# Gated delta-rule attention, dequantised MLP, then softmax attention

A Trainium2 kernel in raw Bass, and a series of changes to it. Each change is traced through the code, then its result is given.

The printed part centres on a pipeline over 16 key-head groups (kh) and 4 batches (b). PE projects q, k, v and z some steps ahead, forms Gram blocks, merges 32-row inverse blocks up to 128 rows in `pe_merge`, solves in `pe_solve` and forms outputs in `pe_o`. ACT evacuates PSUM and applies activations, DVE runs convolution taps 1 to 3, decay scans and subtractions, Pool takes powers and small inverses, and SP moves blocks by DMA. The streams are ordered only by counted semaphores, most of whose values `at(kh, b, per, k)` computes from the head group and batch. `bU` and `bO` are the same PSUM bank, bank 7, handed between merging and output by the `og` and `u_evac` counts.

## The inputs

The reference program's inputs, by name, type and shape:

~~~text
L0_attn_hidden_states: float32 [4, 256, 256]
L0_attn_W_qkvz: float32 [256, 12288]
L0_attn_W_ba: float32 [256, 64]
L0_attn_conv_w: float32 [8192, 4]
L0_attn_dt_bias: float32 [32]
L0_attn_A_log: float32 [32]
L0_attn_norm_weight: float32 [128]
L0_attn_W_out: float32 [4096, 256]
L0_ffn_wq_gate: int32 [704, 256]
L0_ffn_s_gate: float32 [704]
L0_ffn_wq_up: int32 [704, 256]
L0_ffn_s_up: float32 [704]
L0_ffn_wq_down: int32 [256, 704]
L0_ffn_s_down: float32 [256]
L0_c: float32 [4, 256]
L0_wmod: float32 [256, 1536]
L1_attn_wq: float32 [256, 256]
L1_attn_wk: float32 [256, 256]
L1_attn_wv: float32 [256, 256]
L1_attn_wo: float32 [256, 256]
L1_ffn_factors: float32 [8, 256, 256]
L1_ffn_bias: float32 [256]
L1_c: float32 [4, 256]
L1_wmod: float32 [256, 1536]
~~~

## The kernel

This version passes the check below. Parts that the changes do not touch are left out, as marked.

~~~python
import concourse.bass as bass
from concourse import mybir
from contextlib import ExitStack
import numpy as np
F32 = mybir.dt.float32
BF16 = mybir.dt.bfloat16
F32R = mybir.dt.float32r
I32 = mybir.dt.int32
ALU = mybir.AluOpType
ACT = mybir.ActivationFunctionType
AX = mybir.AxisListType
B, T, D = 4, 256, 256
P = 128
NC = T // P
NT = B * NC
KC = D // P
NKH, R = 16, 2
NVH = NKH * R
DK = 128
CW = 2 * DK + 2 * R * DK
TAPS = 4
BLK = 32
NBLK = P // BLK
HALF = P // 2
SLOTS = NC * NBLK * B * R
HID = 704
HT = (HID + P - 1) // P
HREM = HID - (HT - 1) * P
NH1, HD = 16, 16
RANK = 8
MODS = 6
def build(nc, x_d, wqkvz_d, wba_d, convw_d, dtb_d, alog_d, nw_d, wout_d, wg_d, sg_d, wu_d, su_d, wd_d, sd_d,
# ... lines 33 to 35 left out
    def sem(name):
        if name not in sems:
            sems[name] = outer.enter_context(nc.semaphore(name))
        return sems[name]
    def wait(eng, name, value):
        if isinstance(value, int) and value <= 0:
            return
        eng.wait_ge(sem(name), value)
    class Chain:
        def __init__(self, eng, name):
            self.eng, self.name, self.n = eng, name, 0
# ... lines 47 to 50 left out
    with outer:
        def sb(name, shape, dt=F32, ctx=outer):
            return ctx.enter_context(nc.sbuf_tensor(name, shape, dt))
        bank = [outer.enter_context(nc.psum_tensor(f"bank{i}", [P, 512], F32)) for i in range(8)]
        alpha_dr = nc.dram_tensor("alpha_scratch", [NVH, B * T], F32, kind="Internal").ap()
        gates_dr = nc.dram_tensor("gates_scratch", [2 * 2, B, D], F32, kind="Internal").ap()
        blkin_dr = nc.dram_tensor("blk_in_scratch", [B, NBLK, NC, R, BLK, BLK], F32, kind="Internal").ap()
        tinv_dr, ttin_dr = (nc.dram_tensor(name, [B, NBLK, NC, R, BLK, BLK], F32, kind="Internal").ap()
# ... lines 59 to 108 left out
        def ba(which):
            return bank[2][:].rearrange("p (n x r) -> p n x r", x=2, r=R)[:, :, which, :]
        with ExitStack() as s0:
            wmod = [sb(f"wmod{l}", [P, KC, MODS * D], ctx=s0) for l in range(2)]
            cin = sb("cin", [P, 2, KC, B], ctx=s0)
# ... lines 114 to 166 left out
            def _(dve):
# ... lines 168 to 184 left out
                gc.after(nc.vector.tensor_tensor(gx[:].rearrange("p t (h r) -> p t h r", r=R), ba(1).rearrange("p (t h) r -> p t h r", t=NT),
                                                 dtb[:].rearrange("p (h r) -> p h r", r=R).unsqueeze(1).broadcast_to([P, NT, NKH, R]), ALU.add))
                nc.vector.scalar_tensor_tensor(gn[:], gx[:], -1.0, gx[:], ALU.mult, ALU.min).then_inc(sem("g_neg"), 1)
                dve.wait_ge(sem("g_act"), 1)
# ... lines 189 to 243 left out
        with ExitStack() as s1:
# ... lines 245 to 266 left out
            BP = [sb(f"BP{p}", [P, B, R, 2, T + P], ctx=s1) for p in range(2)]
# ... lines 268 to 271 left out
            U = sb("U", [P, B, NC * R, HALF], ctx=s1)
            UT = sb("UT", [P, B, NC * R, P], ctx=s1)
# ... lines 274 to 278 left out
            Y = sb("Y", [P, NC, R, DK], ctx=s1)
# ... lines 280 to 283 left out
            bQK, bG2, bV, bZ, bVT, bF, bX, bO = bank
            bG1, bOT, bU = bQK, bVT, bO
            NTS = 2 + 2 * (BLK - 1)
            def at(kh, b, per, k=0):
                return kh * (B * per) + (b * per + k)
            LEAD_QK, LEAD_GRAM, LEAD_VZ = 2 * B, 2 * B - 1, 3
            NG = NKH * B
# ... lines 291 to 293 left out
            def exists(kh, b, n):
                return not isinstance(kh, int) or 0 <= B * kh + b + n < NG
            PARTS = ((0, hh), (1, hh), (0, hl))
            def pe_qk(kh, p, b, t, lead=False):
                if t == 0:
                    if b == 0:
                        wait(nc.tensor, "wqk_split", kh + 1)
                    if lead:
                        wait(nc.tensor, "conv_qk", at(kh, b, 6))
                    else:
                        wait(nc.tensor, "bp", at(kh, b, 4))
                for k in range(KC):
                    for n, (w, h) in enumerate(PARTS):
                        last = nc.tensor.matmul(bQK[:, t * T:(t + 1) * T], wqk[p][w][:, k, t * DK:(t + 1) * DK],
                                                h[:, k, b * T:(b + 1) * T], start=(k + n == 0), stop=(k == KC - 1 and n == 2))
                if t == 1:
                    last.then_inc(sem("qk_mm"), 1)
            def pe_gram0(kh, p, b, g1=bG1):
                i = b % 2
                wait(nc.tensor, "silu_qk", at(kh, b, 1, 1))
                wait(nc.tensor, "square_qk", at(kh, b, 1, 1))
                wait(nc.tensor, "bp", at(kh, b, 4))
                nc.tensor.matmul(g1[:], sqk[i][:, 1, 0:P], sqk[i][:].rearrange("p x t -> p (x t)"), start=True, stop=True)
            def pe_gram1(kh, p, b):
                i = b % 2
                nc.tensor.matmul(bG2[:, 0:2 * P].rearrange("p (x t) -> p x t", x=2), sqk[i][:, 1, P:T], sqk[i][:, :, P:T],
                                 start=True, stop=True)
                for q in range(2):
                    for c in range(NC):
                        last = nc.tensor.matmul(bG2[:, 256 + 2 * q + c:257 + 2 * q + c], sqq[i][:, q, c * P:(c + 1) * P],
                                                ones[:, 0:1], start=True, stop=True)
                last.then_inc(sem("gram"), 1)
            def pe_v(kh, p, b, t):
                if t == 0:
                    if b == 0:
                        wait(nc.tensor, "wvz_split", kh + 1)
                    wait(nc.tensor, "conv_v", at(kh, b, 6))
                for k in range(KC):
                    for n, (w, h) in enumerate(PARTS):
                        last = nc.tensor.matmul(bV[:, t * T:(t + 1) * T], wvz[p][w][:, k, t * DK:(t + 1) * DK],
                                                h[:, k, b * T:(b + 1) * T], start=(k + n == 0), stop=(k == KC - 1 and n == 2))
                if t == 1:
                    last.then_inc(sem("v_mm"), 1)
            def pe_z(kh, p, b, c):
                if c == 0:
                    wait(nc.tensor, "silu_z", at(kh, b, 1))
                for k in range(KC):
                    for n, (w, h) in enumerate(PARTS):
                        last = nc.tensor.matmul(bZ[:, c * 256:(c + 1) * 256], h[:, k, b * T + c * P:b * T + (c + 1) * P],
                                                wvz[p][w][:, k, R * DK:2 * R * DK], start=(k + n == 0), stop=(k == KC - 1 and n == 2))
                if c == 1:
                    last.then_inc(sem("z_mm"), 1)
            def pe_vt(kh, p, b):
                wait(nc.tensor, "silu_v", at(kh, b, 1, 1))
                wait(nc.tensor, "vs", at(kh, b, 2))
                wait(nc.tensor, "ots", at(kh, b, 1, -3))
                for c in range(NC):
                    for h in range(R):
                        n = c * R + h
                        last = nc.tensor.transpose(bVT[:, n * P:(n + 1) * P], sv[b % 2][:, h, c * P:(c + 1) * P], ident)
                last.then_inc(sem("vt"), 1)
            def block_of(p, b, h, x, c, i):
                o = i * P if c == 0 else T
                return BP[p][:, b, h, x, o:o + P]
            def pe_merge(kh, p, g, stage):
                n = 2 * kh + g
                if stage == 0:
                    wait(nc.tensor, "u_zero", 1)
                    for b in (2 * g, 2 * g + 1):
                        wait(nc.tensor, f"t_in0{b}", (kh + 1) * 48)
                        wait(nc.tensor, f"t_in1{b}", (kh + 1) * 64)
                    wait(nc.tensor, "og", at(kh, g, 2))
                else:
                    wait(nc.tensor, "u_evac", n * 6 + (1, 4, 5)[stage - 1])
                for i in range(2):
                    b = 2 * g + i
                    for m in range(NC * R):
                        c, h = divmod(m, R)
                        s = i * NC * R + m
                        low = BP[p][:, b, h, 1, (T if c else 0):(T if c else 0) + P]
                        o32, o64 = slice(s * BLK, (s + 1) * BLK), slice(s * HALF, (s + 1) * HALF)
                        l1 = slice(256 + s * BLK, 256 + (s + 1) * BLK)
                        if stage == 0:
                            nc.tensor.matmul(bU[32:64, o32], low[0:32, 32:64], U[0:32, b, m, 0:32], start=True, stop=True)
                            last = nc.tensor.matmul(bU[96:128, o32], low[64:96, 96:128], U[64:96, b, m, 0:32], start=True, stop=True)
                        elif stage == 1:
                            nc.tensor.matmul(bU[0:32, l1], A1[32:64, s, :], UT[32:64, b, m, 32:64], start=True, stop=True)
                            nc.tensor.matmul(bU[64:96, l1], A1[96:128, s, :], UT[96:128, b, m, 96:128], start=True, stop=True)
                            last = nc.tensor.matmul(bU[32:64, l1], UT[32:64, b, m, 32:64], A1[32:64, s, :], start=True, stop=True)
                        elif stage == 2:
                            last = nc.tensor.matmul(bU[64:128, o64], low[0:64, 64:128], U[0:64, b, m, :], start=True, stop=True)
                        else:
                            last = nc.tensor.matmul(bU[0:64, o64], A2[64:128, s, :], UT[64:128, b, m, 64:128], start=True, stop=True)
                last.then_inc(sem("u_mm"), 1)
            def pe_solve(kh, p, b, n):
                half = bX[:, n % 2 * 256:n % 2 * 256 + 256]
                if n == 0:
                    wait(nc.tensor, "y", at(kh, b, 2))
                    wait(nc.tensor, "u_evac", (2 * kh + b // 2) * 6 + 6)
                    wait(nc.tensor, "vs", at(kh, b, 2, 2))
                elif n == 1:
                    wait(nc.tensor, "y", at(kh, b, 2, 1))
                else:
                    wait(nc.tensor, "r2", at(kh, b, 1, 1))
                for h in range(R):
                    if n == 0:
                        lhs, rhs = UT[:, b, h, :], Vs[:, b, 0, h, :]
                    elif n == 1:
                        lhs, rhs = block_of(p, b, h, 1, 0, 1), Y[:, 0, h, :]
                    else:
                        lhs, rhs = UT[:, b, R + h, :], R2[:, h, :]
                    last = nc.tensor.matmul(half[:, h * P:(h + 1) * P], lhs, rhs, start=True, stop=True)
                last.then_inc(sem("x_mm"), 1)
            def pe_o(kh, p, b, c):
                if c == 0:
                    wait(nc.tensor, "y", at(kh, b, 2, 1))
                    wait(nc.tensor, "og", at(kh, b, 2))
                    if b == 1:
                        wait(nc.tensor, "u_evac", (2 * kh + 1) * 6 + 6)
                else:
                    wait(nc.tensor, "y", at(kh, b, 2, 2))
                for h in range(R):
                    o = bO[:, (c * R + h) * P:(c * R + h + 1) * P]
                    last = nc.tensor.matmul(o, block_of(p, b, h, 0, 0, c), Y[:, 0, h, :], start=True, stop=(c == 0))
                    if c == 1:
                        last = nc.tensor.matmul(o, block_of(p, b, h, 0, 1, 1), Y[:, 1, h, :], start=False, stop=True)
                last.then_inc(sem("o"), 1)
            def pe_ot(kh, p, b):
                wait(nc.tensor, "ogn", at(kh, b, 4, 4))
                v = at(kh, b, 2, 8)
                wait(nc.tensor, "vs", min(v, 2 * NG) if isinstance(v, int) else v)
                for h in range(R):
                    for c in range(NC):
                        n = h * NC + c
                        last = nc.tensor.transpose(bOT[:, n * P:(n + 1) * P], ogn[:, c, h, :], ident)
                last.then_inc(sem("ot"), 1)
            def pe_f(kh, p, b, c):
                if c == 0:
                    wait(nc.tensor, "ots", at(kh, b, 1, 1))
                    wait(nc.tensor, "acc", at(kh, b, 1))
                    if b == 0:
                        wait(nc.tensor, "wo_scaled", kh + 1)
                for h in range(R):
                    last = nc.tensor.matmul(bF[:, c * D:(c + 1) * D], OTs[:, h, c, :], wo[p][:, h, :],
                                            start=(h == 0), stop=(h == R - 1))
                if c == 1:
                    last.then_inc(sem("f"), 1)
            def beside(kh, p, b, n):
                k2, b2 = shift(kh, b, n)
                return (k2, (p + (b + n) // B) % 2, b2) if exists(kh, b, n) else None
            def pe_step(kh, p, b):
                qk, gram, vz, vt, last = (beside(kh, p, b, n) for n in (LEAD_QK, LEAD_GRAM, LEAD_VZ, LEAD_VZ - 1, -1))
                if gram:
                    pe_gram0(*gram)
                    pe_gram1(*gram)
                if vt:
                    pe_vt(*vt)
                if vz:
                    pe_v(*vz, 0)
                if vz:
                    pe_v(*vz, 1)
                if b < 2:
                    pe_merge(kh, p, b, 0)
                if qk:
                    pe_qk(*qk, 0)
                if b < 2:
                    pe_merge(kh, p, b, 1)
                if last:
                    pe_ot(*last)
                if qk:
                    pe_qk(*qk, 1)
                if b < 2:
                    pe_merge(kh, p, b, 2)
                if last:
                    pe_f(*last, 0)
                if b < 2:
                    pe_merge(kh, p, b, 3)
                if last:
                    pe_f(*last, 1)
                pe_solve(kh, p, b, 0)
                if vz:
                    pe_z(*vz, 0)
                pe_solve(kh, p, b, 1)
                if vz:
                    pe_z(*vz, 1)
                pe_solve(kh, p, b, 2)
                pe_o(kh, p, b, 0)
                pe_o(kh, p, b, 1)
            def act_tap0(kh, p, b, name, bk, dst, first):
                wait(nc.scalar, name + "_mm", at(kh, b, 1, 1))
                wait(nc.scalar, "silu_" + name, at(kh, b, 1))
                for t in range(2):
                    nc.scalar.activation(dst[:, t, :], bk[:, t * T:(t + 1) * T], ACT.Copy,
                                         scale=cw[p][:, first + t, TAPS - 1:TAPS]).then_inc(sem("tap0_" + name), 1)
            def act_silu_qk(kh, p, b):
                wait(nc.scalar, "conv_qk", at(kh, b, 6, 6))
                wait(nc.scalar, "gram", at(kh, b, 1, -1))
                wait(nc.scalar, "square_qk", at(kh, b, 1))
                nc.scalar.activation(sqk[b % 2][:], cqk[:], ACT.Silu).then_inc(sem("silu_qk"), 1)
                wait(nc.scalar, "silu_qk", at(kh, b, 1, 1))
                nc.scalar.activation(sqq[b % 2][:], sqk[b % 2][:], ACT.Square).then_inc(sem("square_qk"), 1)
            def act_silu_z(kh, p, b):
                wait(nc.scalar, "z_mm", at(kh, b, 1, 1))
                nc.scalar.activation(zs[:, b].rearrange("p c n -> p (c n)"), bZ[:], ACT.Silu).then_inc(sem("silu_z"), 1)
            def act_silu_v(kh, p, b):
                wait(nc.scalar, "conv_v", at(kh, b, 6, 6))
                wait(nc.scalar, "vt", at(kh, b, 1, -1))
                nc.scalar.activation(sv[b % 2][:], cv[:], ACT.Silu).then_inc(sem("silu_v"), 1)
            def act_vs(kh, p, b):
                wait(nc.scalar, "vt", at(kh, b, 1, 1))
                wait(nc.scalar, "pow", at(kh, b, 1, 1))
                for c in range(NC):
                    nc.scalar.activation(Vs[:, b, c], bVT[:, c * 256:(c + 1) * 256].rearrange("p (h d) -> p h d", h=R), ACT.Copy,
                                         scale=vsc[p][:, b, 2 + c:3 + c]).then_inc(sem("vs"), 1)
            def act_y(kh, p, b, c):
                n = 0 if c == 0 else 2
                wait(nc.scalar, "x_mm", at(kh, b, 3, n + 1))
                if c == 0:
                    wait(nc.scalar, "o", at(kh, b, 2))
                nc.scalar.activation(Y[:, c], bX[:, n % 2 * 256:n % 2 * 256 + 256].rearrange("p (h d) -> p h d", h=R),
                                     ACT.Copy).then_inc(sem("y"), 1)
            def act_merge(kh, p, g, stage):
                bs = slice(2 * g, 2 * g + 2)
                wait(nc.scalar, "u_mm", (2 * kh + g) * 4 + stage + 1)
                def level1(r):
                    return bU[r, 256:512].rearrange("p (b m n) -> p b m n", b=2, m=NC * R)
                if stage == 0:
                    nc.scalar.activation(A1[:].rearrange("p s n -> p (s n)"), bU[:, 0:256], ACT.Copy, scale=-1.0).then_inc(sem("u_evac"), 1)
                elif stage == 1:
                    nc.scalar.activation(U[32:64, bs, :, 0:32], level1(slice(32, 64)), ACT.Copy).then_inc(sem("u_evac"), 1)
                    nc.scalar.activation(UT[0:32, bs, :, 32:64], level1(slice(0, 32)), ACT.Copy).then_inc(sem("u_evac"), 1)
                    nc.scalar.activation(UT[64:96, bs, :, 96:128], level1(slice(64, 96)), ACT.Copy).then_inc(sem("u_evac"), 1)
                elif stage == 2:
                    nc.scalar.activation(A2[64:128].rearrange("p s n -> p (s n)"), bU[64:128, :], ACT.Copy, scale=-1.0).then_inc(sem("u_evac"), 1)
                else:
                    nc.scalar.activation(UT[0:64, bs, :, 64:128], bU[0:64, :].rearrange("p (b m n) -> p b m n", b=2, m=NC * R),
                                         ACT.Copy).then_inc(sem("u_evac"), 1)
            def act_ss(kh, p, b):
                wait(nc.scalar, "pow", at(kh, b, 1, 7))
                for c in range(NC):
                    wait(nc.scalar, "og", at(kh, b, 2, c + 1))
                    for h in range(R):
                        n = c * R + h
                        wait(nc.scalar, "ss", at(kh, b, 4, n))
                        nc.scalar.activation(junk[:], og[b % 2][:, c, h, :], ACT.Square, accum_out=pin[b % 2][:, 4 + n:5 + n]).then_inc(sem("ss"), 1)
            def act_ogn(kh, p, b):
                wait(nc.scalar, "pow", at(kh, b, 1, 9))
                wait(nc.scalar, "ot", at(kh, b, 1))
                for c in range(NC):
                    for h in range(R):
                        n = c * R + h
                        nc.scalar.activation(ogn[:, c, h, :], og[b % 2][:, c, h, 0:DK], ACT.Copy, scale=vsc[p][:, b, 4 + n:5 + n]).then_inc(sem("ogn"), 1)
            def act_split_qk(kh, p):
                wait(nc.scalar, f"qk_in{p}", (kh - p) * 24 + 48)
                wait(nc.scalar, "qk_mm", at(kh - 1, 0, 1))
                nc.scalar.activation(wqk[p][0][:], rqk[:], ACT.Copy).then_inc(sem("wqk_high"), 1)
# ... lines 550 to 553 left out
            def act_turn(kh):
                wait(nc.scalar, "t_step", (kh + 1) * NTS)
                wait(nc.scalar, "t_out1", kh * 32)
                nc.scalar.activation(Tt[:], Tn[:].rearrange("s j i -> s i j"), ACT.Copy).then_inc(sem("t_turned"), 1)
            def act_ots(kh, p, b):
                wait(nc.scalar, "ot", at(kh, b, 1, 1))
                wait(nc.scalar, "f", at(kh, b, 1))
                nc.scalar.activation(OTs[:].rearrange("p h c t -> p (h c t)"), bOT[:], ACT.Copy).then_inc(sem("ots"), 1)
            def act_step(kh, p, b):
                qk, vz, vt, last = (beside(kh, p, b, n) for n in (LEAD_QK, LEAD_VZ, LEAD_VZ - 1, -1))
                if last:
                    act_ss(*last)
                if vt:
                    act_silu_z(*vt)
                if vt:
                    act_vs(*vt)
                if vz:
                    act_tap0(*vz, "v", bV, cv, 2)
                if b < 2:
                    act_merge(kh, p, b, 0)
                if last:
                    act_ogn(*last)
                if b < 2:
                    act_merge(kh, p, b, 1)
                if last:
                    act_ots(*last)
                if qk:
                    act_tap0(*qk, "qk", bQK, cqk, 0)
                if b < 2:
                    act_merge(kh, p, b, 2)
                if b == B - 1 and exists(kh, b, 1):
                    act_turn(kh + 1)
                if vz:
                    act_silu_v(*vz)
                if b < 2:
                    act_merge(kh, p, b, 3)
                splits(kh, p, b, act_split_qk, act_split_vz)
                act_y(kh, p, b, 0)
                if qk:
                    act_silu_qk(*qk)
                act_y(kh, p, b, 1)
            def dve_tap(kh, p, b, name, bk, dst, first, s):
                for t in range(2):
                    if s == 1:
                        wait(nc.vector, "tap0_" + name, at(kh, b, 2, 2))
                    else:
                        wait(nc.vector, "conv_" + name, at(kh, b, 6, 2 * (s - 2) + t + 1))
                    nc.vector.scalar_tensor_tensor(dst[:, t, s:T], bk[:, t * T:(t + 1) * T - s],
                                                   cw[p][:, first + t, TAPS - 1 - s:TAPS - s], dst[:, t, s:T],
                                                   ALU.mult, ALU.add).then_inc(sem("conv_" + name), 1)
            def dve_scan(kh, p, b, n):
                if b == 0 and n == 0:
                    wait(nc.vector, f"qk_in{p}", (kh - p) * 24 + 48)
                h = n % R
                wait(nc.vector, "bp", at(kh, b, 4))
                if n < R:
                    nc.vector.tensor_tensor_scan(E1[:, h, :], alb[p][:, h, b * T:(b + 1) * T], eye[:], 0.0,
                                                 ALU.mult, ALU.add).then_inc(sem("scan"), 1)
                else:
                    nc.vector.tensor_tensor_scan(E2[:, h, :], alb[p][:, h, b * T + P:(b + 1) * T], ident, 0.0,
                                                 ALU.mult, ALU.add).then_inc(sem("scan"), 1)
            def dve_split_qk(kh, p):
                wait(nc.vector, "wqk_high", kh + 1)
                nc.vector.tensor_tensor(wqk[p][1][:], rqk[:], wqk[p][0][:].bitcast(F32), ALU.subtract).then_inc(sem("wqk_split"), 1)
            def dve_split_vz(kh, p):
                wait(nc.vector, "wvz_high", kh + 1)
                nc.vector.tensor_tensor(wvz[p][1][:], rvz[:], wvz[p][0][:].bitcast(F32), ALU.subtract).then_inc(sem("wvz_split"), 1)
            def splits(kh, p, b, split_qk, split_vz):
                if b == 2 and exists(kh + 3, 0, 0):
                    split_qk(kh + 3, 1 - p)
                if b == 3 and exists(kh + 2, 0, 0):
                    split_vz(kh + 2, p)
            def dve_bet(kh, p):
                src = beta[:, :, kh * R:kh * R + R] if isinstance(kh, int) else beta[:, :, bass.ds(kh * R, R)]
                nc.vector.tensor_copy(bet[p][:], src).then_inc(sem("bet"), 1)
            def dve_wo(kh, p):
# ... lines 630 to 643 left out
            def dve_bp(kh, p, b, h, g1=bG1):
                i = b % 2
                if h == 0:
                    wait(nc.vector, "cj", at(kh, b, 1, 1))
                    wait(nc.vector, "scan", at(kh, b, 4, 4))
                nc.vector.scalar_tensor_tensor(BP[p][:, b, h, :, 0:T], g1[:].rearrange("p (x t) -> p x t", x=2), cj[i][:, 0, h:h + 1],
                                               E1[:, h, :].unsqueeze(1).broadcast_to([P, 2, T]), ALU.mult, ALU.mult).then_inc(sem("bp"), 1)
                nc.vector.scalar_tensor_tensor(BP[p][:, b, h, :, T:T + P], bG2[:, 0:2 * P].rearrange("p (x t) -> p x t", x=2), cj[i][:, 1, h:h + 1],
                                               E2[:, h, :].unsqueeze(1).broadcast_to([P, 2, P]), ALU.mult, ALU.mult).then_inc(sem("bp"), 1)
            def dve_r2(kh, p, b):
                wait(nc.vector, "x_mm", at(kh, b, 3, 2))
                nc.vector.tensor_tensor(R2[:], Vs[:, b, 1], bX[:, 256:512].rearrange("p (h d) -> p h d", h=R), ALU.subtract).then_inc(sem("r2"), 1)
            def dve_og(kh, p, b):
                for c in range(NC):
                    wait(nc.vector, "o", at(kh, b, 2, 2))
                    wait(nc.vector, "silu_z", at(kh, b, 1, 1))
                    if c == 0:
                        wait(nc.vector, "ogn", at(kh, b, 4, -4))
                    nc.vector.scalar_tensor_tensor(og[b % 2][:, c, :, 0:DK], bO[:, c * 256:(c + 1) * 256].rearrange("p (h d) -> p h d", h=R),
                                                   vsc[p][:, b, c:c + 1], zs[:, b, c, :].rearrange("p (h d) -> p h d", h=R), ALU.mult, ALU.mult).then_inc(sem("og"), 1)
            def dve_acc(kh, p, b):
                wait(nc.vector, "f", at(kh, b, 1, 1))
                a = acc[:, NC * b:NC * (b + 1), :].rearrange("p c d -> p (c d)")
                wait(nc.vector, "acc", at(kh, b, 1, 1 - B))
                nc.vector.tensor_tensor(a, a, bF[:], ALU.add).then_inc(sem("acc"), 1)
            def dve_step(kh, p, b):
                qk, gram, vz, last = (beside(kh, p, b, n) for n in (LEAD_QK, LEAD_GRAM, LEAD_VZ, -1))
                def taps_qk(n):
                    if qk:
                        dve_tap(*qk, "qk", bQK, cqk, 0, n)
                def taps_v(n):
                    if vz:
                        dve_tap(*vz, "v", bV, cv, 2, n)
                if last:
                    dve_og(*last)
                if b == 0:
                    dve_wo(kh, p)
                if gram and gram[2] == 0:
                    dve_bet(gram[0], gram[1])
                if gram:
                    dve_scales(*gram)
                    dve_bp(*gram, 0)
                if gram:
                    dve_bp(*gram, 1)
                for n in range(1, TAPS):
                    taps_v(n)
                for n in range(1, TAPS):
                    taps_qk(n)
                if last:
                    dve_acc(*last)
                dve_r2(kh, p, b)
                if qk:
                    for n in range(2 * R):
                        dve_scan(*qk, n)
                splits(kh, p, b, dve_split_qk, dve_split_vz)
            def pool_pow(gram, last):
                lo, hi = (0 if gram else 4), (8 if last else 4)
                if gram:
                    kh, p, b = gram
                    wait(nc.gpsimd, "nrm", at(kh, b, 1, 1))
                if last:
                    kh, p, b = last
                    wait(nc.gpsimd, "ss", at(kh, b, 4, 4))
                    wait(nc.gpsimd, "og", at(kh, b, 2, 2))
                nc.gpsimd.tensor_tensor(vsc[p][:, b, lo:hi], pin[b % 2][:, lo:hi], npow[:, lo:hi], ALU.pow).then_inc(sem("pow"), 1)
            SPLIT = {0: (0, 0), 1: (0, 14), 2: (14, 24), 3: (24, BLK - 1)}
# ... lines 710 to 731 left out
            def pool_step(kh, p, b):
                pool_pow(beside(kh, p, b, LEAD_GRAM), beside(kh, p, b, -1))
                if kh + 1 < NKH:
                    if b == 0:
                        pool_inverse_start(kh + 1)
                    pool_inverse(kh + 1, *SPLIT[b])
            def sp_load_qk(kh):
# ... lines 739 to 742 left out
                nc.sync.dma_start(rqk[:], wqkvz_d[:, kh * CW:kh * CW + 2 * DK].rearrange("(k p) n -> p k n", p=P)).then_inc(sem(f"qk_in{p}"), 16)
                nc.sync.dma_start(cw[p][:, 0:2, :], convw_d[0:2 * NKH * P].rearrange("(x g p) s -> p x g s", x=2, p=P)[:, :, kh, :])\
                    .then_inc(sem(f"qk_in{p}"), 16)
                nc.sync.dma_start(alb[p].rearrange("p r t -> p (r t)"),
                                  alpha_dr[kh * R:(kh + 1) * R, :].rearrange("(o r) t -> o (r t)", o=1).broadcast_to([P, R * B * T]))\
                    .then_inc(sem(f"qk_in{p}"), 16)
            def sp_load_vz(kh):
# ... lines 750 to 752 left out
                nc.sync.dma_start(rvz[:], wqkvz_d[:, kh * CW + 2 * DK:(kh + 1) * CW].rearrange("(k p) n -> p k n", p=P)).then_inc(sem(f"vz_in{p}"), 16)
                nc.sync.dma_start(cw[p][:, 2:4, :], convw_d.rearrange("(g p) s -> p g s", p=P)[:, 2 * NKH + kh * R:2 * NKH + (kh + 1) * R, :])\
                    .then_inc(sem(f"vz_in{p}"), 16)
            def sp_load_wo(kh):
                wait(nc.sync, "f", at(kh - 1, 0, 1))
                nc.sync.dma_start(wo[kh % 2][:], wout_d[kh * R * DK:(kh + 1) * R * DK, :].rearrange("(h p) n -> p h n", p=DK)).then_inc(sem("wo_in"), 16)
            PER_B = SLOTS // B
            def sp_blocks_in(kh, b):
                wait(nc.sync, "bp", at(kh, b, 4, 4))
                wait(nc.sync, "blk_in", kh * 16 * B)
                for n in range(NBLK):
                    r = slice(n * BLK, (n + 1) * BLK)
                    for c in range(NC):
                        i = (T if c else 0) + n * BLK
                        nc.sync.dma_start(blkin_dr[b, n, c].rearrange("h j i -> j h i"),
                                          BP[kh % 2][r, b, :, 1, i:i + BLK]).then_inc(sem(f"blk_dr{b}"), 16)
# ... lines 769 to 796 left out
            def _(sp):
# ... lines 798 to 811 left out
                sp_blocks_out(0)
                for kh in range(NKH - 1):
                    for b in range(B - 1):
                        sp_blocks_turn(kh + 1, b)
                    sp_blocks_in(kh + 1, B - 1)
                    sp_blocks_turn(kh + 1, B - 1)
                    if kh + 3 < NKH:
                        sp_load_qk(kh + 3)
                    if kh + 2 < NKH:
                        sp_load_vz(kh + 2)
                    sp_load_wo(kh + 1)
                    if kh + 2 < NKH:
                        for b in range(B - 1):
                            sp_blocks_in(kh + 2, b)
                    sp_blocks_out(kh + 1)
                sp.wait_ge(sem("scan"), 4 * NG)
                for b in range(B):
                    sp.dma_start(x[:, NC * b:NC * (b + 1), :], x_d[b].rearrange("(c p) d -> p c d", p=P)).then_inc(sem("x_in"), 16)
            def steps(one, kh, p):
                for b in range(B):
                    one(kh, p, b)
            @block.tensor
            def _(pe):
                pe.wait_ge(sem("const1"), 1)
                for g in range(LEAD_QK):
                    kh, b = divmod(g, B)
                    for t in range(2):
                        pe_qk(kh, kh, b, t, lead=True)
                    if g:
                        gk, gb = divmod(g - 1, B)
                        pe_gram0(gk, gk, gb, bX)
                        pe_gram1(gk, gk, gb)
                    if 0 <= g - B < LEAD_VZ:
                        for t in range(2):
                            pe_v(0, 0, b, t)
                        for c in range(NC):
                            pe_z(0, 0, b, c)
                        if b:
                            pe_vt(0, 0, b - 1)
                steps(pe_step, 0, 0)
                for kh in range(1, NKH):
                    steps(pe_step, kh, kh % 2)
                pe_ot(NKH - 1, 1, B - 1)
                for c in range(NC):
                    pe_f(NKH - 1, 1, B - 1, c)
            @block.scalar
            def _(act):
                act_split_qk(0, 0)
                act_split_vz(0, 0)
                for g in range(LEAD_QK):
                    kh, b = divmod(g, B)
                    if g == 2:
                        act_split_qk(1, 1)
                        act_split_vz(1, 1)
                    act_tap0(kh, kh, b, "qk", bQK, cqk, 0)
                    act_silu_qk(kh, kh, b)
                    if 0 <= g - B < LEAD_VZ:
                        act_tap0(0, 0, b, "v", bV, cv, 2)
                        if b:
                            act_silu_z(0, 0, b - 1)
                            act_vs(0, 0, b - 1)
                        act_silu_v(0, 0, b)
                act_split_qk(2, 0)
                act_turn(0)
                steps(act_step, 0, 0)
                for kh in range(1, NKH):
                    steps(act_step, kh, kh % 2)
                act_ss(NKH - 1, 1, B - 1)
                act_ogn(NKH - 1, 1, B - 1)
                act_ots(NKH - 1, 1, B - 1)
            @block.vector
            def _(dve):
                dve.wait_ge(sem("const1"), 1)
                dve.wait_ge(sem("nw_in"), 16)
                nc.vector.tensor_scalar(nw[:], nw[:], float(DK) ** 0.5, None, ALU.mult).then_inc(sem("nw_scaled"), 1)
                nc.vector.memset(bU[:], 0.0).then_inc(sem("u_zero"), 1)
                dve_split_qk(0, 0)
                dve_split_vz(0, 0)
                for g in range(LEAD_QK):
                    kh, b = divmod(g, B)
                    if g == 2:
                        dve_split_qk(1, 1)
                        dve_split_vz(1, 1)
                    if b == 0:
                        dve_bet(kh, kh)
                    for n in range(1, TAPS):
                        dve_tap(kh, kh, b, "qk", bQK, cqk, 0, n)
                    if g:
                        gk, gb = divmod(g - 1, B)
                        dve_scales(gk, gk, gb)
                        for h in range(R):
                            dve_bp(gk, gk, gb, h, bX)
                    for n in range(2 * R):
                        dve_scan(kh, kh, b, n)
                    if 0 <= g - B < LEAD_VZ:
                        for n in range(1, TAPS):
                            dve_tap(0, 0, b, "v", bV, cv, 2, n)
                dve_split_qk(2, 0)
                dve.wait_ge(sem("acc0"), 1)
                steps(dve_step, 0, 0)
                for kh in range(1, NKH):
                    steps(dve_step, kh, kh % 2)
                dve_og(NKH - 1, 1, B - 1)
                dve_acc(NKH - 1, 1, B - 1)
            @block.gpsimd
            def _(pool):
                n = 0
                for t, v in ((ones[:], 1.0), (npow[:, 0:2], -0.5), (npow[:, 2:4], 0.5), (npow[:, 4:8], -0.5),
                             (og[0][:, :, :, DK:DK + 1], (DK * DK * 1e-6) ** 0.5), (og[1][:, :, :, DK:DK + 1], (DK * DK * 1e-6) ** 0.5)):
                    nc.gpsimd.memset(t, v).then_inc(sem("const1a"), 1)
                    n += 1
                pool.wait_ge(sem("const1a"), n)
                nc.gpsimd.memset(tmp[:], 0.0).then_inc(sem("const1"), 1)
# ... lines 925 to 931 left out
                pool_inverse(0, 0, BLK - 1)
                for kh in range(NKH):
                    for b in range(B):
                        pool_step(kh, kh % 2, b)
                pool_pow(None, (NKH - 1, 1, B - 1))
        mid.close()
        gates = sb("gates", [P, 2, 2, B, D])
# ... lines 939 to 948 left out
        wn1 = sb("wn1", [P, 4, KC, D])
        with ExitStack() as s2:
            wraw = [sb(f"wraw{i}", [P, HT, D], I32, ctx=s2) for i in range(2)]
            draw = sb("draw", [P, KC, HID], I32, ctx=s2)
# ... lines 953 to 961 left out
            def rows(m):
                return P if m < HT - 1 else HREM
            @block.sync
            def _(sp):
# ... lines 966 to 978 left out
            def _(pool):
                ln_pool(pool, 1)
# ... lines 981 to 1007 left out
            def _(act):
                ln_scalar(act, 1, 0, 3, 4)
                for n in range(3 * HT):
# ... lines 1011 to 1014 left out
                    if i < 2:
                        nc.scalar.activation(wT[i][:, :, m * P:m * P + r], bk[:, 0:2 * P].rearrange("p (k r) -> p k r", k=2)[:, :, 0:r],
                                             ACT.Copy).then_inc(sem("wT"), 1)
                    else:
                        nc.scalar.activation(dT[0:r, m, :], bk[0:r, 0:D], ACT.Copy).then_inc(sem("wT"), 1)
                for n in range(2 * HT):
# ... lines 1021 to 1026 left out
            def _(pe):
                ln_tensor(pe, 1)
                for n in range(3 * HT):
                    i, m = divmod(n, HT)
                    r = rows(m)
                    pe.wait_ge(sem("deq"), 2 * HT + KC if i == 2 else n + 1)
                    wait(pe, "wT", n - 1)
                    bk = bank[2 + n % 2]
                    for k in range(KC):
                        if i < 2:
                            last = nc.tensor.transpose(bk[:, k * P:k * P + r], wnat[i][0:r, m, k * P:(k + 1) * P], ident[0:r, 0:r])
                        else:
                            last = nc.tensor.transpose(bk[0:r, k * P:(k + 1) * P], dnat[:, k, m * P:m * P + r], ident)
                    last.then_inc(sem("wtr"), 1)
# ... lines 1041 to 1065 left out
        with ExitStack() as s3:
# ... lines 1067 to 1072 left out
            VE = HD + 1
            v1 = sb("v1", [P, NT, NH1, VE], ctx=s3)
            NBUF, NBT = 8, 4
# ... lines 1076 to 1083 left out
            NBH = B * NH1
            HS = float(HD) ** -0.5
            GR = 4
            LAG_T, LAG_PV, LAG_NORM, LAG_AT, LAG_O = 4, 5, 6, 7, 9
# ... lines 1088 to 1091 left out
            def ended(n, lag):
                return (n - lag) // NH1 if n >= lag and (n - lag) % NH1 == NH1 - 1 and (n - lag) // NH1 < B else None
            def ended_before(m, lag):
                return sum(1 for b in range(B) if NH1 * b + NH1 - 1 + lag - LAG_T < m)
# ... lines 1096 to 1166 left out
            def _(act):
                for n in range(4 * KC):
                    i, k = divmod(n, KC)
                    act.wait_ge(sem("w1tr"), n + 1)
                    nc.scalar.activation(wT1[:, i, k, :], bank[2 + n % 2][:, 0:D], ACT.Copy, scale=-HS if i == 0 else 1.0).then_inc(sem("w1T"), 1)
                ln_scalar(act, 2, 1, 0, 1)
                act.wait_ge(sem("sel"), 1)
# ... lines 1174 to 1205 left out
            def _(pe):
# ... lines 1207 to 1216 left out
                for n in range(2 * 2 * KC):
                    th, i, m = n // 4, n // 2 % 2, n % 2
                    if th:
                        if i == 0 or m == 0:
                            wait(pe, "q1_act", m + 1 if i == 0 else 3)
                        if i == 0 or m == 1:
                            wait(pe, "qk1_dve", m + 1 if i == 0 else 3)
                    for k in range(KC):
                        last = nc.tensor.matmul(bank[4 + n % 4][:], wT1[:, i, k, m * P:(m + 1) * P], hT[:, k, th * 512:(th + 1) * 512],
# ... lines 1226 to 1240 left out
                def scores(n):
                    wait(pe, "masked", 2 * n)
                    for c in range(NC):
                        lo, w = (0, P) if c == 0 else (P, 2 * P)
                        for j in range(GR):
                            b, i, m, par, rg, h = head(n + j)
# ... lines 1247 to 1250 left out
                def turned(m):
                    pe.wait_ge(sem("expo"), 2 * (m + 1))
                    wait(pe, f"pt{m % 2}", m // 2)
                    if m % 2 == 0:
                        wait(pe, "res1a", ended_before(m, LAG_O))
                    else:
                        wait(pe, "atT", ended_before(m, LAG_AT))
                    for j in range(3):
# ... lines 1259 to 1313 left out
            def _(pool):
                ln_pool(pool, 3)
# ... lines 1316 to 1348 left out
_INS = ['L0_attn_hidden_states', 'L0_attn_W_qkvz', 'L0_attn_W_ba', 'L0_attn_conv_w', 'L0_attn_dt_bias', 'L0_attn_A_log',
# ... lines 1350 to 1352 left out
def kernel(**inputs):
# ... lines 1354 to 1357 left out
    for name in _INS:
        a = np.ascontiguousarray(inputs[name])
        arrays[f"in_{name}"] = a
        args.append(nc.dram_tensor(f"in_{name}", a.shape, mybir.dt.from_np(a.dtype), kind="ExternalInput").ap())
    args.append(nc.dram_tensor("out_x", (B, T, D), F32, kind="ExternalOutput").ap())
# ... lines 1363 to 1366 left out
~~~

## The check

Each version is built for the chip and then run in the instruction-level simulator with its race detector on. The run must end, and the outputs must be finite and agree with the reference within bounds. A version can fail by a data race (a PSUM bank conflict among them), a semaphore race, a deadlock, NaN or inf, wrong values, a read of memory that it has not written, or a refusal by the build. The simulator fills memory that was never written with NaN and refuses most reads of bytes that still belong to an earlier tile.

## Change 1, to the kernel above

~~~diff
--- before.py
+++ after.py
@@ -446,38 +446,57 @@
                 if gram:
                     pe_gram0(*gram)
                     pe_gram1(*gram)
+                if b == 1:
+                    pe_merge(kh, p, 1, 0)
+                if b:
+                    pe_solve(kh, p, b, 0)
                 if vt:
                     pe_vt(*vt)
+                if b == 1:
+                    pe_merge(kh, p, 1, 1)
+                if b:
+                    pe_solve(kh, p, b, 1)
                 if vz:
                     pe_v(*vz, 0)
+                if b == 1:
+                    pe_merge(kh, p, 1, 2)
                 if vz:
                     pe_v(*vz, 1)
-                if b < 2:
-                    pe_merge(kh, p, b, 0)
+                if b == 1:
+                    pe_merge(kh, p, 1, 3)
+                if b == 0:
+                    pe_merge(kh, p, 0, 0)
+                if b:
+                    pe_solve(kh, p, b, 2)
                 if qk:
                     pe_qk(*qk, 0)
-                if b < 2:
-                    pe_merge(kh, p, b, 1)
+                if b == 0:
+                    pe_merge(kh, p, 0, 1)
                 if last:
                     pe_ot(*last)
                 if qk:
                     pe_qk(*qk, 1)
-                if b < 2:
-                    pe_merge(kh, p, b, 2)
+                if b == 0:
+                    pe_merge(kh, p, 0, 2)
                 if last:
                     pe_f(*last, 0)
-                if b < 2:
-                    pe_merge(kh, p, b, 3)
+                if b == 0:
+                    pe_merge(kh, p, 0, 3)
+                else:
+                    pe_o(kh, p, b, 0)
                 if last:
                     pe_f(*last, 1)
-                pe_solve(kh, p, b, 0)
+                if b == 0:
+                    pe_solve(kh, p, b, 0)
                 if vz:
                     pe_z(*vz, 0)
-                pe_solve(kh, p, b, 1)
+                if b == 0:
+                    pe_solve(kh, p, b, 1)
                 if vz:
                     pe_z(*vz, 1)
-                pe_solve(kh, p, b, 2)
-                pe_o(kh, p, b, 0)
+                if b == 0:
+                    pe_solve(kh, p, b, 2)
+                    pe_o(kh, p, b, 0)
                 pe_o(kh, p, b, 1)
             def act_tap0(kh, p, b, name, bk, dst, first):
                 wait(nc.scalar, name + "_mm", at(kh, b, 1, 1))
@@ -563,35 +582,49 @@
                 qk, vz, vt, last = (beside(kh, p, b, n) for n in (LEAD_QK, LEAD_VZ, LEAD_VZ - 1, -1))
                 if last:
                     act_ss(*last)
+                if b == 1:
+                    act_merge(kh, p, 1, 0)
                 if vt:
                     act_silu_z(*vt)
+                if b:
+                    act_y(kh, p, b, 0)
                 if vt:
                     act_vs(*vt)
+                if b == 1:
+                    act_merge(kh, p, 1, 1)
                 if vz:
                     act_tap0(*vz, "v", bV, cv, 2)
-                if b < 2:
-                    act_merge(kh, p, b, 0)
+                if b == 1:
+                    act_merge(kh, p, 1, 2)
+                if b == 0:
+                    act_merge(kh, p, 0, 0)
                 if last:
                     act_ogn(*last)
-                if b < 2:
-                    act_merge(kh, p, b, 1)
+                if b == 1:
+                    act_merge(kh, p, 1, 3)
+                if b:
+                    act_y(kh, p, b, 1)
+                if b == 0:
+                    act_merge(kh, p, 0, 1)
                 if last:
                     act_ots(*last)
                 if qk:
                     act_tap0(*qk, "qk", bQK, cqk, 0)
-                if b < 2:
-                    act_merge(kh, p, b, 2)
+                if b == 0:
+                    act_merge(kh, p, 0, 2)
                 if b == B - 1 and exists(kh, b, 1):
                     act_turn(kh + 1)
                 if vz:
                     act_silu_v(*vz)
-                if b < 2:
-                    act_merge(kh, p, b, 3)
+                if b == 0:
+                    act_merge(kh, p, 0, 3)
                 splits(kh, p, b, act_split_qk, act_split_vz)
-                act_y(kh, p, b, 0)
+                if b == 0:
+                    act_y(kh, p, b, 0)
                 if qk:
                     act_silu_qk(*qk)
-                act_y(kh, p, b, 1)
+                if b == 0:
+                    act_y(kh, p, b, 1)
             def dve_tap(kh, p, b, name, bk, dst, first, s):
                 for t in range(2):
                     if s == 1:
@@ -683,6 +716,8 @@
                 if gram:
                     dve_scales(*gram)
                     dve_bp(*gram, 0)
+                if b:
+                    dve_r2(kh, p, b)
                 if gram:
                     dve_bp(*gram, 1)
                 for n in range(1, TAPS):
@@ -691,7 +726,8 @@
                     taps_qk(n)
                 if last:
                     dve_acc(*last)
-                dve_r2(kh, p, b)
+                if b == 0:
+                    dve_r2(kh, p, b)
                 if qk:
                     for n in range(2 * R):
                         dve_scan(*qk, n)
~~~

For b ≥ 1 the change issues pe_merge of group 1, pe_solve, act_merge, act_y, dve_r2 and the first pe_o earlier within each step, and leaves b == 0 in its old order. Two things are to be checked: whether the waits of the reordered PE, ACT and DVE streams can all be met without a cycle, and whether pe_merge writes bU only after dve_og has read bO in that bank.

In step b = 1 PE now issues merge stage 0, solve 0, stage 1, solve 1, stages 2 and 3, then solve 2, all before `pe_qk(*qk, 0)`. ACT follows the same sequence: `act_merge` 0, `act_y(kh, p, b, 0)`, `act_merge` 1 to 3, `act_y(kh, p, b, 1)`. PE's `u_evac` waits of 1, 4 and 5 past `n * 6` match ACT's 1 + 3 + 1 increments.

`dve_r2` waits for the batch's second `x_mm`, from solve 1. Ahead of solve 1, PE and ACT need from this step's DVE work only `dve_og`, the first call. `pe_qk` needs the `bp` counts of `dve_bp(*gram, 1)`, issued behind `dve_r2`, but solve 1 precedes `pe_qk`. For b = 2 and 3 the merges drop out. Every moved wait looks back, so no cycle closes.

`bU` and `bO` are bank 7. Group 1 waits `og` for 8 * kh + 2, which includes both increments of `dve_og` for batch 0. Batch 1's `pe_o` comes later and waits `u_evac` for `(2 * kh + 1) * 6 + 6`. The reads therefore end before the merge writes.

Verdict: it passes the check.

Result: the version passed the check.

## Change 2, on top of change 1

~~~diff
--- before.py
+++ after.py
@@ -358,7 +358,6 @@
             def pe_merge(kh, p, g, stage):
                 n = 2 * kh + g
                 if stage == 0:
-                    wait(nc.tensor, "u_zero", 1)
                     for b in (2 * g, 2 * g + 1):
                         wait(nc.tensor, f"t_in0{b}", (kh + 1) * 48)
                         wait(nc.tensor, f"t_in1{b}", (kh + 1) * 64)
@@ -863,6 +862,7 @@
                 sp.wait_ge(sem("scan"), 4 * NG)
                 for b in range(B):
                     sp.dma_start(x[:, NC * b:NC * (b + 1), :], x_d[b].rearrange("(c p) d -> p c d", p=P)).then_inc(sem("x_in"), 16)
+            LOOP = (1, NKH - 4)
             def steps(one, kh, p):
                 for b in range(B):
                     one(kh, p, b)
@@ -885,7 +885,10 @@
                         if b:
                             pe_vt(0, 0, b - 1)
                 steps(pe_step, 0, 0)
-                for kh in range(1, NKH):
+                with pe.Fori(*LOOP, 2) as kh:
+                    steps(pe_step, kh, 1)
+                    steps(pe_step, kh + 1, 0)
+                for kh in range(NKH - 3, NKH):
                     steps(pe_step, kh, kh % 2)
                 pe_ot(NKH - 1, 1, B - 1)
                 for c in range(NC):
@@ -910,7 +913,10 @@
                 act_split_qk(2, 0)
                 act_turn(0)
                 steps(act_step, 0, 0)
-                for kh in range(1, NKH):
+                with act.Fori(*LOOP, 2) as kh:
+                    steps(act_step, kh, 1)
+                    steps(act_step, kh + 1, 0)
+                for kh in range(NKH - 3, NKH):
                     steps(act_step, kh, kh % 2)
                 act_ss(NKH - 1, 1, B - 1)
                 act_ogn(NKH - 1, 1, B - 1)
@@ -945,7 +951,10 @@
                 dve_split_qk(2, 0)
                 dve.wait_ge(sem("acc0"), 1)
                 steps(dve_step, 0, 0)
-                for kh in range(1, NKH):
+                with dve.Fori(*LOOP, 2) as kh:
+                    steps(dve_step, kh, 1)
+                    steps(dve_step, kh + 1, 0)
+                for kh in range(NKH - 3, NKH):
                     steps(dve_step, kh, kh % 2)
                 dve_og(NKH - 1, 1, B - 1)
                 dve_acc(NKH - 1, 1, B - 1)
~~~

The change drops pe_merge's wait on u_zero and rolls head groups 1 to 12 of the PE, ACT and DVE streams into Fori loops handling two groups per pass. Two things are to be checked: whether the first pe_merge is still ordered after the memset of bU, and whether exists, beside and the wait values give the unrolled work, parities and counts when kh is a loop variable.

`nc.vector.memset(bU[:], 0.0)` stands in the DVE prologue directly before `dve_split_qk(0, 0)`. PE's first `pe_qk` waits `wqk_split` for 1, raised by that split, and its last prologue turn runs `pe_gram0` for gk = 1, gb = 2, which waits `bp` for 16 + 8 = 24. Vector instructions leave a strict FIFO queue, and dozens lie between the memset and the 24th `bp`. The first `pe_merge` sits in `steps(pe_step, 0, 0)`, after that prologue, so it follows the memset.

`Fori(1, 12, 2)` gives kh = 1, 3, 5, 7, 9, 11, so groups 1 to 12 run with parities 1 and 0; 13 to 15 stay unrolled. `exists` answers true for a loop variable. With integers it would too: indices run from 4 - 1 = 3 to 51 + 8 = 59, below 64, and `exists(kh + 3, 0, 0)` reaches 60. `at` is linear in kh, `beside` derives parity from p, and `min(v, 2 * NG)` would not bite at 108. Work and counts match the unrolled form.

Verdict: it passes the check.

Result: the version passed the check.

## Change 3, to the kernel above

~~~diff
--- before.py
+++ after.py
@@ -358,7 +358,6 @@
             def pe_merge(kh, p, g, stage):
                 n = 2 * kh + g
                 if stage == 0:
-                    wait(nc.tensor, "u_zero", 1)
                     for b in (2 * g, 2 * g + 1):
                         wait(nc.tensor, f"t_in0{b}", (kh + 1) * 48)
                         wait(nc.tensor, f"t_in1{b}", (kh + 1) * 64)
~~~

The change removes the wait on u_zero from stage 0 of pe_merge and keeps the DVE memset of bU that increments it. Two things are to be checked: whether the remaining waits on the PE stream order that memset before the first pe_merge matmul into bU, and whether act_merge stage 0 reads bU[:, 0:256] only after the memset has completed.

The memset of `bU` is issued on DVE just before `dve_split_qk(0, 0)`. In the PE prologue, `pe_qk` for kh = 0, b = 0 waits `wqk_split` for 1, which that split raises on completion. In the last turn, g = 7, `pe_gram0` for gk = 1, gb = 2 waits `bp` for 24, four increments for each of six batches. The Trainium skill's PSUM page says the VectorE queue is strict FIFO. Its VectorE page says one op in between removes a stale tail. Dozens of ops separate the memset from the 24th `bp`. `pe_merge` first runs in step (0, 0), behind these waits, so its matmuls follow the memset.

`act_merge` stage 0 waits `u_mm` for 1, attached to the last matmul of that first `pe_merge` stage. It reads `bU[:, 0:256]`; the matmuls fill partitions 32 to 63 and 96 to 127, and the memset fills the other 64. ACT therefore reads after PE, and PE wrote after DVE.

Verdict: it passes the check.

Result: the version passed the check.

## Change 4, on top of change 1

~~~diff
--- before.py
+++ after.py
@@ -358,7 +358,6 @@
             def pe_merge(kh, p, g, stage):
                 n = 2 * kh + g
                 if stage == 0:
-                    wait(nc.tensor, "u_zero", 1)
                     for b in (2 * g, 2 * g + 1):
                         wait(nc.tensor, f"t_in0{b}", (kh + 1) * 48)
                         wait(nc.tensor, f"t_in1{b}", (kh + 1) * 64)
@@ -920,7 +919,6 @@
                 dve.wait_ge(sem("const1"), 1)
                 dve.wait_ge(sem("nw_in"), 16)
                 nc.vector.tensor_scalar(nw[:], nw[:], float(DK) ** 0.5, None, ALU.mult).then_inc(sem("nw_scaled"), 1)
-                nc.vector.memset(bU[:], 0.0).then_inc(sem("u_zero"), 1)
                 dve_split_qk(0, 0)
                 dve_split_vz(0, 0)
                 for g in range(LEAD_QK):
~~~

The change removes both the DVE memset that zeroes bU and the wait on u_zero in stage 0 of pe_merge. Two things are to be checked: whether every partition of bU[:, 0:256] that act_merge stage 0 reads has been written before its first read, and whether the rows of A1 and A2 that later matmuls consume come only from rows of bU that pe_merge writes.

`pe_merge` stage 0 writes `bU[32:64, o32]` and `bU[96:128, o32]`. With s from 0 to 7 and BLK = 32 these cover columns 0 to 255, but only 64 of the 128 partitions. `act_merge` stage 0 waits `u_mm` for 1 and copies `bU[:, 0:256]`, every partition, into `A1`. The PE prologue fills `bQK`, `bX`, `bG2`, `bV`, `bZ` and `bVT`, and the first `pe_o` into this bank comes behind all four merge stages. It was the deleted memset that covered partitions 64 to 95. In step (0, 0) the first copy thus reads 32 partitions by 256 columns of bank 7 that no line has written.

Stage 1 of `pe_merge` consumes `A1[32:64, s, :]` and `A1[96:128, s, :]`, rows that stage 0 wrote. `A2[64:128]` comes from `bU[64:128, :]`, which stage 2 fills with 8 x 64 = 512 columns. The unwritten rows enter no matmul, so a chip would copy leftover bits into unused rows unharmed. The check nevertheless refuses the read itself.

Verdict: it reads memory that it has not written, or goes out of bounds.

Result: the version read memory that it had not written, or went out of bounds.

~~~text
RuntimeError: Attempt to read data for psum tensor bank7 (id: 8) accessed memory that's partially uninitialized
~~~

## Change 5, on top of change 1

~~~diff
--- before.py
+++ after.py
@@ -610,8 +610,8 @@
                     act_ots(*last)
                 if qk:
                     act_tap0(*qk, "qk", bQK, cqk, 0)
-                if b == 0:
-                    act_merge(kh, p, 0, 2)
+                if b < 2:
+                    act_merge(kh, p, b, 2)
                 if b == B - 1 and exists(kh, b, 1):
                     act_turn(kh + 1)
                 if vz:
~~~

The change widens the condition on the act_merge stage 2 call that follows act_tap0 for qk in act_step from b == 0 to b < 2, and passes b as the group. Two things are to be checked: whether the u_evac increments per group match the six that the waits assume, and whether each stage 2 evacuation is ordered against PE's writes to bU and its reads of A2.

One pass of `act_merge` over a group raises `u_evac` 1 + 3 + 1 + 1 = 6 times. In step b = 1, ACT already calls `act_merge(kh, p, 1, 2)` after `act_tap0` for v; the widened line calls it again after `act_tap0` for qk. Group 1 then raises `u_evac` 7 times. At kh = 1, stage 1's wait for 2 * 6 + 1 = 13 would pass before `A1` is refilled, a fault one head group later.

The second call waits `u_mm` for 7 at kh = 0, long met. `A2`'s reader, stage 3, is finished, since `act_merge(kh, p, 1, 3)` waited `u_mm` for 8. But that call also brought `u_evac` to 12, the count `pe_o(kh, p, 1, 0)` waits for before it writes `bO`, which is bank 7. ACT's furthest wait on PE so far, `qk_mm`, covers PE through `pe_qk(*qk, 1)`; PE then issues `pe_f(*last, 0)` and `pe_o(kh, p, b, 0)`.

So ACT reads `bU[64:128, :]` while PE writes all 128 partitions of the bank, unordered. The Trainium skill's PSUM page calls two engines on one bank and quadrant at once a collision.

Verdict: it fails with a data race.

Result: the version failed with a data race.

~~~text
PsumBankConflict: PSUM bank conflict (core 0): Activation READ(bank7) and the earlier PE WRITE(bank7) both use PSUM bank 7, partitions 64-95, and nothing orders them: the earlier instruction is PE instruction #504 and engine Activation is only synchronized with PE instructions through #500. Two engines may not access one 2048-byte PSUM bank within the same 32-partition quadrant at the same time, reads included and whether or not their bytes overlap (here partitions 0-127 on PE and 64-127 on Activation): the bank is one single-ported RAM per partition and the hardware does not arbitrate. On trn2 the NEFF runs to completion and NRT reports TRAINIUM_NC_ERROR_TYPE_PSUM_COLLISION (NRT_EXEC_COMPLETED_WITH_ERR, code 1004), a colliding read can return corrupted data and a colliding Activation or DVE write is mostly dropped; measured for every pairing of a PE write, an Activation read or write and a DVE read or write in one block, clean across quadrants and across banks. Order the two with a semaphore wait, or put them on different banks. (neuron-cc's scheduler fences such pairs, in a pass concourse does not run; Tile serializes the accesses to each PSUM bank.)
[cut]
~~~

## Change 6, on top of change 1

~~~diff
--- before.py
+++ after.py
@@ -358,7 +358,6 @@
             def pe_merge(kh, p, g, stage):
                 n = 2 * kh + g
                 if stage == 0:
-                    wait(nc.tensor, "u_zero", 1)
                     for b in (2 * g, 2 * g + 1):
                         wait(nc.tensor, f"t_in0{b}", (kh + 1) * 48)
                         wait(nc.tensor, f"t_in1{b}", (kh + 1) * 64)
~~~

The change removes pe_merge's stage 0 wait on u_zero from the reordered kernel, while the DVE stream still zeroes bU and increments that semaphore. Two things are to be checked: whether act_merge's first read of bU[:, 0:256] is ordered after the memset, and whether the t_in0 and t_in1 waits, with earlier PE waits on DVE work, place the memset before the first pe_merge matmul.

`act_merge(0, 0, 0, 0)` waits `u_mm` for 1, raised by the last matmul of the first `pe_merge` stage 0. It reads `bU[:, 0:256]`, while that stage writes only partitions 32 to 63 and 96 to 127; the rest comes from the memset. The read thus inherits whatever PE had waited for before that stage, and holds if PE was behind the memset.

For kh = 0, `t_in0` and `t_in1` ask for 48 and 64, counts that reach PE from outside the DVE stream. Earlier PE waits name DVE directly. The prologue waits `wqk_split` for 1, from the instruction right after the memset; `pe_qk` for kh = 1, b = 3 waits `conv_qk` for 24 + 18 = 42, six tap increments for each of seven batches; `pe_gram0` for gk = 1, gb = 2 waits `bp` for 24. DVE's queue is strict FIFO, so all of these follow the memset by up to dozens of instructions. In step (0, 0) group 0 merges after both `pe_v` calls, group 1 only in step b = 1. DVE and PE therefore write bank 7 in sequence.

Verdict: it passes the check.

Result: the version passed the check.
